# A change to a kernel

A Trainium2 kernel in raw Bass. Each change is traced through the code before it is run; then its result is given, and at the end why.

## The inputs

From the reference program:

~~~python
kernel_name = 'mk_gps_d1_gnn_r8_b9fd58'
~~~

The reference program's inputs, by name, type and shape:

~~~text
x: float32 [1250, 512]
src: int32 [20000]
dst: int32 [20000]
edge_attr_8: float32 [20000, 8]
L0_gnn_Wq: float32 [512, 512]
L0_gnn_bq: float32 [512]
L0_gnn_Wk: float32 [512, 512]
L0_gnn_bk: float32 [512]
L0_gnn_Wv: float32 [512, 512]
L0_gnn_bv: float32 [512]
L0_gnn_Wo: float32 [512, 512]
L0_gnn_bo: float32 [512]
L0_mix_w_qkv: float32 [1536, 512]
L0_mix_w_out: float32 [512, 512]
L0_mix_gamma: float32 [512]
L0_ffn_Wg: float32 [512, 8]
L0_ffn_W1: float32 [8, 512, 1024]
L0_ffn_b1: float32 [8, 1024]
L0_ffn_W2: float32 [8, 1024, 512]
L0_ffn_b2: float32 [8, 512]
~~~

## The kernel

This version passes the check below. Parts that the changes do not touch are left out, as marked.

~~~python
import numpy as np
import concourse.bass as bass
from concourse import mybir
from contextlib import ExitStack
F32, BF16, I32 = mybir.dt.float32, mybir.dt.bfloat16, mybir.dt.int32
ALU, ACT, AX = mybir.AluOpType, mybir.ActivationFunctionType, mybir.AxisListType
P = 128
N, D = 1250, 512
HEADS, DK = 8, 64
E = 20000
NT = (N + P - 1) // P
NPAD = NT * P
LAST = N - (NT - 1) * P
KC = D // P
EPS = 1e-5
EP = 125
ET = E // EP
EG = 4
GROUPS = ET // EG
TURN = 4
KVB = 4
SD = 2
SG = 10
LG = 16
S = 4
ROWS = N + E // S
RT = (ROWS + P - 1) // P
MG = (RT + 3) // 4
REC = 2 + HEADS
BIG = 1e30
NOBODY = 1e6
NONODE = 4096.0
YW = DK + 1
NE, HID = 8, 1024
HC = HID // P
TOPK = 2
XT = (TOPK * N + NE * (P - 1) + NE) // P
HH = HID // 512
NCH = [(0, 512), (512, 512), (1024, N - 1024)]
KB = 1024
class Steps:
    def __init__(self, eng, sem):
        self.eng, self.sem, self.done, self.base, self.k = eng, sem, 0, None, 0
    def link(self, ins):
        ins.then_inc(self.sem, 1)
        self.k += 1
        self.eng.wait_ge(self.sem, self.k + (self.done if self.base is None else self.base))
    def enter(self, n, per_turn):
        self.done += self.k
        self.k, self.per_turn = 0, per_turn
        self.base = n * per_turn + self.done
    def leave(self, turns):
        assert self.k == self.per_turn, self.k
        self.done += turns * self.per_turn
        self.base, self.k = None, 0
def gps_layer(nc, x, src, dst, edge_attr, Wq, bq, Wk, bk, Wv, bv, Wo, bo, w_qkv, w_out, gamma,
              Wg, W1, b1, W2, b2, out):
    ctx = ExitStack()
    with ctx:
        base = ((nc.sbuf_base + 63) // 64) * 64
        def at(name, kb, shape, dt=F32):
            return place(name, shape, dt, base + int(kb * KB))
        def place(name, shape, dt, offset):
            size = int(np.prod(shape[1:])) * mybir.dt.size(dt)
            assert offset + size <= base + 206 * KB, name
            return nc.alloc_sbuf_tensor_at(name, shape, dt, offset=offset)
        def sem(name):
            return ctx.enter_context(nc.semaphore(name))
# ... lines 69 to 89 left out
        X = at("X", 16, [P, NT, D])
# ... lines 91 to 93 left out
        before = at("before", 97, [P, 2, EG, P], BF16)
# ... lines 95 to 113 left out
        parts = at("parts", 174, [P, ET, 2])
# ... lines 115 to 127 left out
        XNT = at("XNT", 36, [P, KC, NPAD])
# ... lines 129 to 132 left out
        raw = at("raw", 56, [P, 12, D])
# ... lines 134 to 136 left out
        QT = at("QT", 56, [P, KC, NPAD])
        qs = [at(f"qs{j}", 76 + 2 * j, [P, D]) for j in range(2)]
        KT = at("KT", 172, [P, KC, NPAD])
        KE = at("KE", 36, [P, NT, D])
        V = at("V", 128, [P, NT, D])
# ... lines 142 to 155 left out
        table = at("table", 6, [P, RT, S, REC])
        YR = at("YR", 44, [P, RT, HEADS, YW])
        kv_at = [148, 166, 184, 16]
        KV = [at(f"KV{b}", kv_at[b], [P, S, 2 * D]) for b in range(KVB)]
        QG = [at(f"QG{b}", kv_at[b] + 16, [P, D]) for b in range(KVB)]
# ... lines 161 to 166 left out
        LT = at("LT", 148, [HEADS, RT * P])
# ... lines 168 to 172 left out
        Y = at("Y", 176, [P, NT + 1, HEADS, YW])
        yden = at("yden", 202, [P, NT, HEADS])
        YN = at("YN", 44, [P, NT, D])
        YT = at("YT", 64, [P, KC, NPAD])
        Wo_s = at("Wo_s", 84, [P, KC, D])
        HT = at("HT", 36, [P, KC, NPAD])
        hn = at("hn", 72, [P, NT, D])
        b1_all = at("b1_all", 156, [P, NE, HID])
        b2_all = at("b2_all", 56, [P, NE, D])
        Wg_s = at("Wg_s", 188, [P, KC, NE])
        rl, rp, rt, both, pos_e, before_t, total_t, upto_t = (
            at(n, 189 + 0.375 * i, [P, NT, NE]) for i, n in enumerate(
# ... lines 185 to 197 left out
        owner_f = at("owner_f", 195.25, [P, XT])
        owner_i = at("owner_i", 195.375, [P, XT], I32)
        owner_slot = at("owner_slot", 195.5, [P, XT], I32)
        owner_need = at("owner_need", 195.625, [P, XT], I32)
        W1_s = at("W1_s", 92, [P, 2, KC * HID])
        W2_s = at("W2_s", 124, [P, 2, HC * D])
        hrow = at("hrow", 36, [P, 2, D])
        hTt = at("hTt", 40, [P, 2, KC, P])
        hid = at("hid", 44, [P, 2, HID])
        yt = at("yt", 52, [P, 2, D])
        hidT = at("hidT", 196, [P, 1, HC, P])
        back = at("back", 36, [P, 4, D])
        psum = ctx.enter_context(nc.psum_tensor("psum", [P, 8, 512], F32))
        bank = [psum[:, i, :] for i in range(8)]
        def bf(b):
            return bank[b][:, 0:256].bitcast(BF16)
        sent_h = nc.dram_tensor("tokens_by_expert", [XT * P, D], F32, kind="Internal").ap()
        got_y = nc.dram_tensor("expert_rows", [XT * P, D], F32, kind="Internal").ap()
        q_dram = nc.dram_tensor("q_rows", [NPAD, D], F32, kind="Internal").ap()
        x_dram = nc.dram_tensor("residual", [NPAD, D], F32, kind="Internal").ap()
        kv_dram = nc.dram_tensor("kv_rows", [NPAD, 2 * D], F32, kind="Internal").ap()
        table_d = nc.dram_tensor("sorted_edges", [RT * P * S, REC], F32, kind="Internal").ap()
        names = """consts edges_in pad_ready x_in empty_ready empty_out onehot_lo_ready loT_psum loT_ready
# ... lines 221 to 224 left out
            std_ready kv_zero idx_ready pv_act logit_ready prob_ready pv_ready y_psum y_copied lt_psum
            lt_done nodes_ready seg_chunk m_back m_scan w_ready w_exp onehot_n_ready yr_scaled
            merge_psum merged yn_ready yt_psum yt_done wo_psum wo_done x_away x_back xs_ready
            lin_psum lin_done zero_ready zero_out den_ready parts_ready experts_in tokens_sent
            th_psum th_ready hid_psum hid_biased hid_ready hidT_psum hidT_ready ye_psum ye_ready
            owners_ready both_ready ranks_psum combined back_zero x_done h_ready ht_psum ht_done
            r_psum r_ready r_exp out_done records_ready act_passed pool_passed""".split()
# ... lines 232 to 234 left out
        sent = [sem(f"sent{j}") for j in range(2)]
        hrow_in = [sem(f"hrow_in{j}") for j in range(2)]
        y_out = [sem(f"y_out{j}") for j in range(2)]
        back_in = [sem(f"back_in{j}") for j in range(4)]
        wts = {n: sem("in_" + n) for n in ("wqkv", "raw", "rawo", "bias", "gamma", "table", "wo", "wg", "b1", "b2")}
        q = type("Semaphores", (), q)
        block = ctx.enter_context(nc.Block())
        def in_turns(eng, step):
            assert GROUPS == TURN * NT
            for g in range(TURN):
                step(g, 0, g, max(0, 2 - g), 0)
            with eng.Fori(1, NT - 1) as n:
                for u in range(TURN):
                    step(n * TURN + u, n, u, 0, 0)
            for g in range(GROUPS - TURN, GROUPS + 2):
                step(g, g // TURN, g % TURN, 0, max(0, 1 + g - GROUPS))
        def apart(eng):
            eng.sem_inc(q.act_passed if eng.engine == mybir.EngineType.Activation else q.pool_passed, 1)
        @block.sync
        def _(sp):
            sp.wait_ge(q.pad_ready, 1)
            sp.dma_start(X[:, 0:NT - 1, :], x[0:(NT - 1) * P, :].rearrange("(t p) d -> p t d", p=P)).then_inc(q.x_in, 16)
            sp.dma_start(X[0:LAST, NT - 1, :], x[(NT - 1) * P:N, :]).then_inc(q.x_in, 16)
            sp.wait_ge(q.pad_ready, 2)
            sp.dma_start(src_i[0:EP, :], src.rearrange("(p t) -> p t", t=ET)).then_inc(q.edges_in, 16)
            sp.dma_start(dst_i[0:EP, :], dst.rearrange("(p t) -> p t", t=ET)).then_inc(q.edges_in, 16)
            sp.dma_start(att[0:EP, :], edge_attr.rearrange("(p t) h -> p (t h)", t=ET)).then_inc(q.edges_in, 16)
            for i, w in enumerate((Wq, Wk, Wv)):
                sp.dma_start(Wqkv[:, i, :, :], w.rearrange("(k p) d -> p k d", p=P)).then_inc(wts["wqkv"], 16)
            def row(to, b, arrived):
                sp.dma_start(to[:, :], b.rearrange("(a d) -> a d", a=1).broadcast_to([P, D])).then_inc(arrived, 16)
            for t, b in ((bias_q, bq), (bias_k, bk), (bias_v, bv), (bias_o, bo)):
                row(t, b, wts["bias"])
            sp.wait_ge(q.empty_ready, 1)
            sp.dma_start(table_d.rearrange("(p r) c -> p (r c)", p=P), empty[:, :, :]).then_inc(q.empty_out, 16)
            sp.wait_ge(q.zero_ready, 1)
            sp.dma_start(sent_h.rearrange("(t p) d -> p t d", p=P), zero_rows[:, :].unsqueeze(1).broadcast_to([P, XT, D])).then_inc(q.zero_out, 16)
            sp.wait_ge(q.empty_out, 16)
            sp.dma_start(raw_o[:, :, :], w_out.rearrange("(g p) d -> p g d", p=P)).then_inc(wts["rawo"], 16)
            with sp.Fori(0, NT) as n:
                for u in range(3):
                    rows = (q_dram if u == 0 else kv_dram).rearrange("(t p) d -> p t d", p=P)[:, bass.ds(n, 1), :] \
                        .rearrange("p a d -> p (a d)")
                    sp.wait_ge(q.send_ready, n * 3 + u + 1)
                    sp.dma_start(rows if u == 0 else rows[:, (u - 1) * D:u * D], send[u % 2][:, :]).then_inc(sent[u % 2], 16)
            sp.dma_start(raw[:, :, :], w_qkv.rearrange("(g p) d -> p g d", p=P)).then_inc(wts["raw"], 16)
            sp.wait_ge(q.places_ready, 1)
            row(gamma_b, gamma, wts["gamma"])
            for j in range(2):
                sp.wait_ge(scat[j], 16 * (ET // 2))
            sp.dma_start(table[:, :, :, :], table_d.rearrange("(t p s) c -> p t (s c)", p=P, s=S)
                         .rearrange("p t (s c) -> p t s c", s=S)).then_inc(wts["table"], 16)
            for i in range(NT):
                sp.wait_ge(q.x_done, i + 1)
                sp.dma_start(x_dram[i * P:(i + 1) * P, :], X[:, i, :]).then_inc(q.x_away, 16)
            sp.wait_ge(q.y_psum, RT)
            sp.dma_start(X[:, :, :], x_dram.rearrange("(t p) d -> p t d", p=P)).then_inc(q.x_back, 16)
            sp.wait_ge(q.merged, RT + 2)
            sp.dma_start(Wo_s[:, :, :], Wo.rearrange("(k p) d -> p k d", p=P)).then_inc(wts["wo"], 16)
            def load_expert(e):
                sp.dma_start(W1_s[:, e % 2, :].rearrange("p (k h) -> p k h", k=KC), W1[e, :, :].rearrange("(k p) h -> p k h", p=P)).then_inc(q.experts_in, 16)
                sp.dma_start(W2_s[:, e % 2, :].rearrange("p (k d) -> p k d", k=HC), W2[e, :, :].rearrange("(k p) d -> p k d", p=P)).then_inc(q.experts_in, 16)
                sp.wait_ge(q.experts_in, 32 * (e + 1))
            load_expert(0)
            load_expert(1)
            sp.wait_ge(q.yn_ready, NT)
            sp.dma_start(b1_all[:, :, :], b1.rearrange("(a e) h -> a e h", a=1).broadcast_to([P, NE, HID])).then_inc(wts["b1"], 16)
            sp.dma_start(Wg_s[:, :, :], Wg.rearrange("(k p) e -> p k e", p=P)).then_inc(wts["wg"], 16)
            sp.wait_ge(q.wo_psum, NT)
            sp.dma_start(b2_all[:, :, :], b2.rearrange("(a e) d -> a e d", a=1).broadcast_to([P, NE, D])).then_inc(wts["b2"], 16)
            sp.wait_ge(q.owners_ready, 1)
            for e in range(2, NE):
                last = sp.value_load(tile_end_i[0:1, e - 2:e - 1], min_val=1, max_val=XT)
                sp.wait_ge(q.ye_psum, last)
                load_expert(e)
            for i in range(NT):
                sp.wait_ge(q.combined, TOPK * (i + 1))
                sp.dma_start(out[i * P:i * P + rows_of(i), :], X[0:rows_of(i), i, :]).then_inc(q.out_done, 16)
            sp.wait_ge(q.out_done, 16 * NT)
        @block.gpsimd
        def _(gp):
# ... lines 316 to 347 left out
            def scatter(n, b, left):
                if left is not None:
                    gp.wait_ge(scat[b], left)
                    apart(gp)
                gp.tensor_copy(stage_i[b][:, :], place_i[:, bass.ds(n * SG, SG)])
                gp.tensor_copy(stage_r[b][:, :, :], records[:, bass.ds(n * SG, SG), :]).then_inc(q.staged, 1)
                gp.wait_ge(q.staged, n + 1)
                apart(gp)
                for j in range(SG):
                    gp.indirect_dma_start(table_d, bass.IndirectOffsetOnAxis(ap=stage_i[b][0:EP, j:j + 1], axis=0),
                                          stage_r[b][0:EP, j, :], None,
                                          bounds_check=RT * P * S - 1, oob_is_err=False).then_inc(scat[b], 16)
# ... lines 360 to 365 left out
            def clear(b):
                gp.memset(QG[b][:, :], 0.0)
                gp.memset(KV[b][:, :, :], 0.0).then_inc(q.kv_zero, 1)
                gp.wait_ge(q.kv_zero, b + 1)
# ... lines 370 to 374 left out
            def gather(t, b):
                gp.tensor_copy(idx[b][:, 0:S], table[:, bass.ds(t, 1), :, 0].rearrange("p a s -> p (a s)"))
                gp.tensor_copy(idx[b][:, S:S + 1], table[:, bass.ds(t, 1), 0, 1]).then_inc(q.idx_ready, 1)
                gp.wait_ge(q.idx_ready, t + 1)
                apart(gp)
                gp.indirect_dma_start(QG[b][:, :], None, q_dram,
                                      bass.IndirectOffsetOnAxis(ap=idx[b][:, S:S + 1], axis=0),
                                      bounds_check=N - 1, oob_is_err=False).then_inc(gath[b], 16)
                for s in range(S):
                    gp.indirect_dma_start(KV[b][:, s, :], None, kv_dram,
                                          bass.IndirectOffsetOnAxis(ap=idx[b][:, s:s + 1], axis=0),
                                          bounds_check=N - 1, oob_is_err=False).then_inc(gath[b], 16)
            for t in range(KVB):
                if t == KVB - 1:
# ... lines 389 to 400 left out
            with gp.Fori(0, RT) as t:
                y = YR[:, bass.ds(t, 1), :, :].rearrange("p a h d -> p (a h) d")
                gp.tensor_tensor(y, y, rowmax[:, bass.ds(t, 1), :].rearrange("p a h -> p (a h)").unsqueeze(2)
                                 .broadcast_to([P, HEADS, YW]), ALU.mult).then_inc(q.yr_scaled, 1)
            gp.wait_ge(q.owners_ready, 1)
            for i in range(NT):
                for k in range(TOPK):
                    gp.indirect_dma_start(sent_h, bass.IndirectOffsetOnAxis(ap=pos_i[:, k, i:i + 1], axis=0), hn[:, i, :], None,
                                          bounds_check=XT * P - 1, oob_is_err=False).then_inc(q.tokens_sent, 16)
            gp.wait_ge(q.tokens_sent, 16 * NT * TOPK)
            def load_rows(i, b):
                gp.dma_start(hrow[:, b, :], sent_h.rearrange("(t p) d -> p t d", p=P)[:, bass.ds(i, 1), :]
                             .rearrange("p a d -> p (a d)")).then_inc(hrow_in[b], 16)
            def store_rows(i, b):
                gp.dma_start(got_y.rearrange("(t p) d -> p t d", p=P)[:, bass.ds(i, 1), :]
                             .rearrange("p a d -> p (a d)"), yt[:, b, :]).then_inc(y_out[b], 16)
            load_rows(0, 0)
            load_rows(1, 1)
            with gp.Fori(0, (XT - 3) // 2) as n:
                for u in range(2):
                    gp.wait_ge(q.th_psum, n * 2 + u + 1)
                    apart(gp)
                    load_rows(n * 2 + u + 2, u)
                    gp.wait_ge(q.ye_ready, n * 2 + u + 3)
                    apart(gp)
                    store_rows(n * 2 + u, u)
            for i in range(XT - 3, XT):
                if i + 2 < XT:
                    gp.wait_ge(q.th_psum, i + 1)
                    load_rows(i + 2, i % 2)
                gp.wait_ge(q.ye_ready, i + 3)
                store_rows(i, i % 2)
            gp.wait_ge(y_out[0], 16 * ((XT + 1) // 2))
            gp.wait_ge(y_out[1], 16 * (XT // 2))
            gp.memset(back[:, :, :], 0.0).then_inc(q.back_zero, 1)
            gp.wait_ge(q.back_zero, 1)
            for m in range(NT * TOPK):
# ... lines 438 to 440 left out
                gp.indirect_dma_start(back[:, m % 4, :], None, got_y, bass.IndirectOffsetOnAxis(ap=pos_i[:, k, i:i + 1], axis=0),
                                      bounds_check=XT * P - 1, oob_is_err=False).then_inc(back_in[m % 4], 16)
        @block.scalar
        def _(act):
            act.wait_ge(q.consts, 1)
            act.wait_ge(q.var_ready, 1)
            act.activation(rstd[:, :], mv[:, :, 1], ACT.Sqrt, bias=eps_c[:, :]).then_inc(q.std_ready, 1)
            def transposed(g, to):
                act.wait_ge(q.tr_psum, g + 1)
                act.copy(to, bank[g % 2][:, :].rearrange("p (a b) -> p a b", a=KC)).then_inc(q.tr_done, 1)
            for i in range(NT):
                transposed(i, XNT[:, :, i * P:(i + 1) * P])
            act.wait_ge(q.tr_done, NT)
            act.copy(XNs[:, :, :], XNT[:, :, 0:P]).then_inc(q.xs_ready, 1)
            def sort_act(g, n, u, first, last):
                if not last:
                    act.wait_ge(q.loT_psum, g + 1)
# ... lines 458 to 500 left out
            def exp_rows(t, b):
                act.wait_ge(q.logit_ready, t + 1)
                act.activation(prob[:, b, :, :], logit[:, b, :, :], ACT.Exp).then_inc(q.prob_ready, 1)
                act.wait_ge(q.prob_ready, t + 1)
                for s in range(SD, S):
                    for h in range(HEADS):
                        val = KV[b][:, s, D + h * DK:D + (h + 1) * DK]
                        a = act.activation(val, val, ACT.Copy, scale=prob[:, b, s, h:h + 1])
                a.then_inc(q.pv_act, 1)
            def copy_rows(t, b):
                act.wait_ge(q.y_psum, t + 1)
                apart(act)
                act.copy(YR[:, bass.ds(t, 1), :, 0:DK],
                         bank[b][:, :].rearrange("p (a h d) -> p a h d", a=1, h=HEADS)).then_inc(q.y_copied, 1)
# ... lines 515 to 520 left out
            for g in range(MG):
                w = min(4 * P, RT * P - 4 * P * g)
                act.wait_ge(q.lt_psum, g + 1)
                act.copy(LT[:, 4 * P * g:4 * P * g + w], bank[g % 2][0:HEADS, 0:w]).then_inc(q.lt_done, 1)
            act.wait_ge(q.w_ready, 1)
            act.activation(rowmax[:, :, :], rowmax[:, :, :], ACT.Exp).then_inc(q.w_exp, 1)
            for i in range(NT):
                act.wait_ge(q.yt_psum, i + 1)
                act.copy(YT[:, :, i * P:(i + 1) * P], bank[i % 2][:, :].rearrange("p (a b) -> p a b", a=KC)).then_inc(q.yt_done, 1)
            act.wait_ge(q.var_ready, 2)
            act.activation(rstd[:, :], mv[:, :, 1], ACT.Sqrt, bias=eps_c[:, :]).then_inc(q.std_ready, 1)
            for i in range(NT):
                act.wait_ge(q.ht_psum, i + 1)
                act.copy(HT[:, :, i * P:(i + 1) * P], bank[i % 2][:, :].rearrange("p (a b) -> p a b", a=KC)).then_inc(q.ht_done, 1)
            act.wait_ge(q.r_ready, 1)
            act.activation(rp[:, :, :], rl[:, :, :], ACT.Exp).then_inc(q.r_exp, 1)
            def copy_tokens(i, b):
                act.wait_ge(q.th_psum, i + 1)
                act.copy(hTt[:, b, :, :], bank[0][:, :].rearrange("p (a b) -> p a b", a=KC)).then_inc(q.th_ready, 1)
            def expert_tile(i, b, last=False):
                act.wait_ge(q.hid_biased, i + 1)
                act.activation(hid[:, b, :], hid[:, b, :], ACT.Gelu_apprx_tanh).then_inc(q.hid_ready, 1)
                if not last:
                    copy_tokens(i + 1, 1 - b)
                act.wait_ge(q.hidT_psum, i + 1)
                act.copy(hidT[:, 0, :, :], psum[:, 3:5, :].rearrange("p a (c n) -> p (a c) n", c=4)).then_inc(q.hidT_ready, 1)
            copy_tokens(0, 0)
            with act.Fori(0, (XT - 1) // 2) as n:
                for u in range(2):
                    expert_tile(n * 2 + u, u)
            expert_tile(XT - 1, (XT - 1) % 2, last=True)
        @block.tensor
        def _(pe):
            pe.wait_ge(q.consts, 1)
            def transpose_tile(g, of):
                if g >= 2:
                    pe.wait_ge(q.tr_done, g - 1)
                for c in range(KC):
                    mm = nc.tensor.transpose(bank[g % 2][:, c * P:(c + 1) * P], of[:, c * P:(c + 1) * P], ident[:, :])
                mm.then_inc(q.tr_psum, 1)
# ... lines 561 to 563 left out
            pe.wait_ge(q.tr_done, NT)
            pe.wait_ge(wts["wqkv"], 48)
            def sort_pe(g, n, u, first, last):
                if not last:
                    pe.wait_ge(q.onehot_lo_ready, g + 1)
# ... lines 569 to 606 left out
            def look_up(g, b):
                for c in range(LG):
                    mm = nc.tensor.matmul(bank[6 + b][:, c * 2 * NT:(c + 1) * 2 * NT],
                                          onehot_loT[:, bass.ds(g * LG + c, 1), :].rearrange("p a b -> p (a b)"),
                                          first_b[:, bass.ds(g * LG + c, 1), :, :].rearrange("p a b c -> p (a b c)"), start=True, stop=True)
                mm.then_inc(q.found_psum, 1)
# ... lines 613 to 622 left out
            def project(u, i, w_of):
                if u >= 2:
                    pe.wait_ge(q.lin_done, u - 1)
                for c in range(KC):
                    mm = nc.tensor.matmul(bank[2 + u % 2][:, :], XNT[:, c, i * P:(i + 1) * P], w_of(c), start=c == 0, stop=c == KC - 1)
                mm.then_inc(q.lin_psum, 1)
# ... lines 629 to 678 left out
            def sum_rows(t, b):
                pe.wait_ge(q.pv_ready, t + 1)
                pe.wait_ge(q.y_copied, t + 1)
                for s in range(S):
                    if s == SD:
                        pe.wait_ge(q.pv_act, t + 1)
                    mm = nc.tensor.matmul(bank[b][:, :], ident[:, :], KV[b][:, s, D:2 * D], start=s == 0, stop=s == S - 1)
                mm.then_inc(q.y_psum, 1)
# ... lines 687 to 707 left out
            def merge(t, j):
                pe.wait_ge(q.onehot_n_ready, t + 1)
                pe.wait_ge(q.yr_scaled, t + 1)
                pe.wait_ge(q.merged, t + 1)
                for b in range(2):
                    for h in range(2):
                        mm = nc.tensor.matmul(bank[4 * (j % 2) + 2 * b + h][:, 0:4 * YW], onehot_n[:, j, b * P:(b + 1) * P],
                                              YR[:, bass.ds(t, 1), 4 * h:4 * h + 4, :].rearrange("p a h d -> p (a h d)"),
                                              start=True, stop=True)
                mm.then_inc(q.merge_psum, 1)
# ... lines 718 to 736 left out
            for i in range(NT):
# ... lines 738 to 742 left out
                mm.then_inc(q.ht_psum, 1)
            pe.wait_ge(wts["wg"], 16)
            pe.wait_ge(q.wo_done, NT)
            pe.wait_ge(q.ht_done, NT)
# ... lines 747 to 751 left out
            nc.tensor.matmul(bank[3][:, 0:NT * NE], low_f[:, :], both[:, :, :].rearrange("p t e -> p (t e)"), start=True, stop=True)
            nc.tensor.matmul(bank[4][:, 0:NT * NE], ones_f[:, :], both[:, :, :].rearrange("p t e -> p (t e)"), start=True, stop=True).then_inc(q.ranks_psum, 1)
            pe.wait_ge(q.owners_ready, 1)
            def transpose_tokens(b, count):
                pe.wait_ge(hrow_in[b], count)
                for c in range(KC):
                    mm = nc.tensor.transpose(bank[0][:, c * P:(c + 1) * P], hrow[:, b, c * P:(c + 1) * P], ident[:, :])
                mm.then_inc(q.th_psum, 1)
            def up(i, b):
                slot = pe.value_load(owner_slot[0:1, bass.ds(i, 1)], min_val=0, max_val=1)
                need = pe.value_load(owner_need[0:1, bass.ds(i, 1)], min_val=32, max_val=32 * NE)
                pe.wait_ge(q.experts_in, need)
                pe.wait_ge(q.th_ready, i + 1)
                for h in range(HH):
                    for c in range(KC):
                        mm = nc.tensor.matmul(bank[1 + h][:, :], hTt[:, b, c, :],
                                              W1_s[:, bass.ds(slot, 1), c * HID + h * 512:c * HID + (h + 1) * 512].rearrange("p a n -> p (a n)"),
                                              start=c == 0, stop=c == KC - 1)
                mm.then_inc(q.hid_psum, 1)
                return slot
            def down(i, b):
                slot = pe.value_load(owner_slot[0:1, bass.ds(i, 1)], min_val=0, max_val=1)
                pe.wait_ge(q.hidT_ready, i + 1)
                pe.wait_ge(q.ye_ready, i + 1)
                for c in range(HC):
                    mm = nc.tensor.matmul(bank[5 + b][:, :], hidT[:, 0, c, :],
                                          W2_s[:, bass.ds(slot, 1), c * D:(c + 1) * D].rearrange("p a n -> p (a n)"),
                                          start=c == 0, stop=c == HC - 1)
                mm.then_inc(q.ye_psum, 1)
            def transpose_hidden(i, b):
                pe.wait_ge(q.hid_ready, i + 1)
                for c in range(HC):
                    mm = nc.tensor.transpose(bank[3 + c // 4][:, (c % 4) * P:(c % 4 + 1) * P], hid[:, b, c * P:(c + 1) * P], ident[:, :])
                mm.then_inc(q.hidT_psum, 1)
# ... lines 786 to 805 left out
        def _(dve):
            v = Steps(dve, q.dve)
            V_ = nc.vector
            def norm_stats(of):
                for i in range(NT):
                    v.link(V_.bn_stats(stats[:, :], of(i)))
                    v.link(V_.bn_aggr(mv[:, i, :], stats[:, :]))
# ... lines 813 to 832 left out
            def send_rows(n, u):
                dve.wait_ge(q.unit_psum, n * 3 + u + 1)
                if not (isinstance(n, int) and n == 0 and u < 2):
                    dve.wait_ge(sent[u % 2], (n * 32, n * 16, n * 32 + 16)[u])
                V_.tensor_tensor(send[u % 2][:, :], bank[6 + u % 2][:, :], (bias_q, bias_k, bias_v)[u][:, :], ALU.add).then_inc(q.send_ready, 1)
# ... lines 838 to 902 left out
            def q_finish(i):
                dve.wait_ge(q.q_exp, i + 1)
                t = qs[i % 2][:, :].rearrange("p (h d) -> p h d", h=HEADS)
                v.link(V_.tensor_reduce(qsum[:, :], t, AX.X, ALU.add))
                v.link(V_.reciprocal(qrec[:, :], qsum[:, :]))
                v.link(V_.tensor_scalar(qrec[:, :], qrec[:, :], DK ** -0.5, None, ALU.mult))
                V_.tensor_tensor(t, t, qrec[:, :].unsqueeze(2).broadcast_to([P, HEADS, DK]), ALU.mult).then_inc(q.q_ready, 1)
# ... lines 910 to 944 left out
            def mix_finish(i):
                dve.wait_ge(q.mixstd_ready, i + 1)
                v.link(V_.reciprocal(rstd[:, i:i + 1], rstd[:, i:i + 1]))
                m = mixo[i % 2][:, :]
                V_.tensor_scalar(m, bank[2 + i % 3][:, :], mv[:, i, 0:1], rstd[:, i:i + 1], ALU.subtract, ALU.mult).then_inc(q.mix_copied, 1)
                dve.wait_ge(q.mix_copied, i + 1)
                v.link(V_.tensor_tensor(m, m, gamma_b[:, :], ALU.mult))
                V_.tensor_tensor(X[:, i, :], X[:, i, :], m, ALU.add).then_inc(q.x_done, 1)
                dve.wait_ge(q.x_done, i + 1)
# ... lines 954 to 962 left out
            def multiply(b, arrived):
                dve.wait_ge(gath[b], arrived)
                k = KV[b][:, :, 0:D]
                v.link(V_.tensor_tensor(k, k, QG[b][:, :].unsqueeze(1).broadcast_to([P, S, D]), ALU.mult))
            def logits(t, b):
                k, lg = KV[b][:, :, 0:D], logit[:, b, :, :]
                rm = rowmax[:, bass.ds(t, 1), :].rearrange("p a h -> p (a h)")
                v.link(V_.tensor_reduce(lg, k.rearrange("p s (h d) -> p s h d", h=HEADS), AX.X, ALU.add))
                v.link(V_.scalar_tensor_tensor(lg, lg, DK ** -0.5, table[:, bass.ds(t, 1), :, 2:REC]
                                               .rearrange("p a s h -> p (a s) h"), ALU.mult, ALU.add))
                v.link(V_.tensor_reduce(rm, lg.rearrange("p s h -> p h s"), AX.X, ALU.max))
                v.link(V_.tensor_scalar(rowfloor[:, :], rm, -BIG / 10, None, ALU.max))
                V_.tensor_tensor(lg, lg, rowfloor[:, :].unsqueeze(1).broadcast_to([P, S, HEADS]), ALU.subtract).then_inc(q.logit_ready, 1)
            def weigh(t, b):
                dve.wait_ge(q.prob_ready, t + 1)
                p, val = prob[:, b, :, :], KV[b][:, :, D:2 * D].rearrange("p s (h d) -> p s h d", h=HEADS)
                V_.tensor_tensor(val[:, 0:SD], val[:, 0:SD], p[:, 0:SD].unsqueeze(3).broadcast_to([P, SD, HEADS, DK]), ALU.mult).then_inc(q.pv_ready, 1)
                V_.tensor_reduce(YR[:, bass.ds(t, 1), :, DK].rearrange("p a h -> p (a h)"), p.rearrange("p s h -> p h s"),
                                 AX.X, ALU.add).then_inc(q.den_ready, 1)
# ... lines 982 to 1016 left out
            def node_onehot(t, j):
                V_.tensor_scalar(onehot_n[:, j, :], iota256[:, :], node_off[:, bass.ds(t, 1)], None, ALU.is_equal).then_inc(q.onehot_n_ready, 1)
            def block_of(t):
                return dve.value_load(block_i[0:1, bass.ds(t, 1)], min_val=0, max_val=NT - 1)
            def add_rows(t, j, blk):
                dve.wait_ge(q.merged, t + 2)
                dve.wait_ge(q.merge_psum, t + 1)
                y = Y[:, bass.ds(blk, 2), :, :].rearrange("p a (g h) d -> p (a g) (h d)", g=2)
                V_.tensor_tensor(y, y, psum[:, 4 * j:4 * j + 4, 0:4 * YW], ALU.add).then_inc(q.merged, 1)
# ... lines 1026 to 1057 left out
            def over(a):
                return a[:, :].unsqueeze(2).broadcast_to([P, NT, NE])
# ... lines 1060 to 1107 left out
            v.link(V_.tensor_scalar(owner_f[:, :], owner_f[:, :], NE - 1.0, None, ALU.min))
            v.link(V_.tensor_copy(owner_i[:, :], owner_f[:, :]))
            v.link(V_.tensor_scalar(owner_slot[:, :], owner_i[:, :], 1, None, ALU.bitwise_and))
            v.link(V_.tensor_scalar(owner_f[:, :], owner_f[:, :], 32.0, 32.0, ALU.mult, ALU.add))
            v.link(V_.tensor_copy(owner_need[:, :], owner_f[:, :]))
            dve.nop().then_inc(q.owners_ready, 1)
            dve.wait_ge(wts["b1"], 16)
            dve.wait_ge(wts["b2"], 16)
            dve.nop().then_inc(q.ye_ready, 2)
            def hidden_bias(i, b):
                e = dve.value_load(owner_i[0:1, bass.ds(i, 1)], min_val=0, max_val=NE - 1)
                dve.wait_ge(q.hid_psum, i + 1)
                V_.tensor_tensor(hid[:, b, :], psum[:, 1:3, :].rearrange("p a n -> p (a n)"),
                                 b1_all[:, bass.ds(e, 1), :].rearrange("p a n -> p (a n)"), ALU.add).then_inc(q.hid_biased, 1)
            def result_bias(i, b, stored):
                e = dve.value_load(owner_i[0:1, bass.ds(i, 1)], min_val=0, max_val=NE - 1)
                if stored is not None:
                    dve.wait_ge(y_out[b], stored)
                dve.wait_ge(q.ye_psum, i + 1)
                V_.tensor_tensor(yt[:, b, :], bank[5 + b][:, :], b2_all[:, bass.ds(e, 1), :].rearrange("p a n -> p (a n)"),
                                 ALU.add).then_inc(q.ye_ready, 1)
            hidden_bias(0, 0)
            for i in range(1, 3):
                hidden_bias(i, i % 2)
                result_bias(i - 1, (i - 1) % 2, None)
            with dve.Fori(0, (XT - 3) // 2) as n:
                for u in range(2):
                    hidden_bias(n * 2 + u + 3, 1 - u)
                    result_bias(n * 2 + u + 2, u, n * 16 + 16)
            result_bias(XT - 1, (XT - 1) % 2, 16 * ((XT - 1) // 2))
            for m in range(NT * TOPK):
                i, k = divmod(m, TOPK)
                r = rows_of(i)
# ... lines 1141 to 1143 left out
                V_.scalar_tensor_tensor(X[0:r, i, :], back[0:r, m % 4, :], gate[0:r, k, i:i + 1], X[0:r, i, :],
                                        ALU.mult, ALU.add).then_inc(q.combined, 1)
def rows_of(i):
    return P if i < NT - 1 else LAST
_INS = ["x", "src", "dst", "edge_attr_8", "L0_gnn_Wq", "L0_gnn_bq", "L0_gnn_Wk", "L0_gnn_bk", "L0_gnn_Wv", "L0_gnn_bv",
        "L0_gnn_Wo", "L0_gnn_bo", "L0_mix_w_qkv", "L0_mix_w_out", "L0_mix_gamma", "L0_ffn_Wg", "L0_ffn_W1", "L0_ffn_b1",
        "L0_ffn_W2", "L0_ffn_b2"]
def kernel(**inputs):
# ... lines 1152 to 1155 left out
    for name in _INS:
        a = np.ascontiguousarray(inputs[name])
        arrays[f"in_{name}"] = a
        args.append(nc.dram_tensor(f"in_{name}", a.shape, mybir.dt.from_np(a.dtype), kind="ExternalInput").ap())
    args.append(nc.dram_tensor("out_x", (N, D), F32, kind="ExternalOutput").ap())
# ... lines 1161 to 1164 left out
~~~

## The check

Each version is built for the chip and then run in the instruction-level simulator with its race detector on. The run must end, and the outputs must be finite and agree with the reference within bounds. A version can fail by a data race, a semaphore race, a deadlock, NaN or inf, wrong values, a read of memory that it has not written, or a refusal by the build. The simulator fills memory that was never written with NaN and refuses most reads of bytes that still belong to an earlier tile.

## Change 1, to the kernel above

~~~diff
--- before.py
+++ after.py
@@ -3,6 +3,7 @@
 from concourse import mybir
 from contextlib import ExitStack
 F32, BF16, I32 = mybir.dt.float32, mybir.dt.bfloat16, mybir.dt.int32
+F32R = mybir.dt.float32r
 ALU, ACT, AX = mybir.AluOpType, mybir.ActivationFunctionType, mybir.AxisListType
 P = 128
 N, D = 1250, 512
@@ -177,8 +178,8 @@
         Wo_s = at("Wo_s", 84, [P, KC, D])
         HT = at("HT", 36, [P, KC, NPAD])
         hn = at("hn", 72, [P, NT, D])
-        b1_all = at("b1_all", 156, [P, NE, HID])
-        b2_all = at("b2_all", 56, [P, NE, D])
+        b1_s = at("b1_s", 6, [P, 2, HID])
+        b2_s = at("b2_s", 189, [P, 2, D])
         Wg_s = at("Wg_s", 188, [P, KC, NE])
         rl, rp, rt, both, pos_e, before_t, total_t, upto_t = (
             at(n, 189 + 0.375 * i, [P, NT, NE]) for i, n in enumerate(
@@ -199,13 +200,17 @@
         owner_i = at("owner_i", 195.375, [P, XT], I32)
         owner_slot = at("owner_slot", 195.5, [P, XT], I32)
         owner_need = at("owner_need", 195.625, [P, XT], I32)
-        W1_s = at("W1_s", 92, [P, 2, KC * HID])
-        W2_s = at("W2_s", 124, [P, 2, HC * D])
+        W1_s = at("W1_s", 124, [P, 2, 2, KC * HID], F32R)
+        W1_raw = at("W1_raw", 124, [P, 2, 2, KC * HID])
+        W2_s = at("W2_s", 60, [P, 2, 2, HC * D], F32R)
+        W2_raw = at("W2_raw", 60, [P, 2, 2, HC * D])
         hrow = at("hrow", 36, [P, 2, D])
-        hTt = at("hTt", 40, [P, 2, KC, P])
-        hid = at("hid", 44, [P, 2, HID])
-        yt = at("yt", 52, [P, 2, D])
-        hidT = at("hidT", 196, [P, 1, HC, P])
+        hTt = at("hTt", 40, [P, 2, 2, KC, P], F32R)
+        hTt_f = at("hTt_f", 40, [P, 2, 2, KC, P])
+        hid = at("hid", 48, [P, 2, HID])
+        yt = at("yt", 56, [P, 2, D])
+        hidT = at("hidT", 196, [P, 2, HC, P], F32R)
+        hidT_f = at("hidT_f", 196, [P, 2, HC, P])
         back = at("back", 36, [P, 4, D])
         psum = ctx.enter_context(nc.psum_tensor("psum", [P, 8, 512], F32))
         bank = [psum[:, i, :] for i in range(8)]
@@ -225,7 +230,7 @@
             std_ready kv_zero idx_ready pv_act logit_ready prob_ready pv_ready y_psum y_copied lt_psum
             lt_done nodes_ready seg_chunk m_back m_scan w_ready w_exp onehot_n_ready yr_scaled
             merge_psum merged yn_ready yt_psum yt_done wo_psum wo_done x_away x_back xs_ready
-            lin_psum lin_done zero_ready zero_out den_ready parts_ready experts_in tokens_sent
+            lin_psum lin_done zero_ready zero_out den_ready parts_ready weights_split th_high hidT_high tokens_sent
             th_psum th_ready hid_psum hid_biased hid_ready hidT_psum hidT_ready ye_psum ye_ready
             owners_ready both_ready ranks_psum combined back_zero x_done h_ready ht_psum ht_done
             r_psum r_ready r_exp out_done records_ready act_passed pool_passed""".split()
@@ -235,8 +240,10 @@
         sent = [sem(f"sent{j}") for j in range(2)]
         hrow_in = [sem(f"hrow_in{j}") for j in range(2)]
         y_out = [sem(f"y_out{j}") for j in range(2)]
+        w1_in, w2_in, b1_in, b2_in, cast = (
+            [sem(f"{n}{j}") for j in range(2)] for n in ("w1_in", "w2_in", "b1_in", "b2_in", "high_parts"))
         back_in = [sem(f"back_in{j}") for j in range(4)]
-        wts = {n: sem("in_" + n) for n in ("wqkv", "raw", "rawo", "bias", "gamma", "table", "wo", "wg", "b1", "b2")}
+        wts = {n: sem("in_" + n) for n in ("wqkv", "raw", "rawo", "bias", "gamma", "table", "wo", "wg")}
         q = type("Semaphores", (), q)
         block = ctx.enter_context(nc.Block())
         def in_turns(eng, step):
@@ -291,22 +298,36 @@
             sp.dma_start(X[:, :, :], x_dram.rearrange("(t p) d -> p t d", p=P)).then_inc(q.x_back, 16)
             sp.wait_ge(q.merged, RT + 2)
             sp.dma_start(Wo_s[:, :, :], Wo.rearrange("(k p) d -> p k d", p=P)).then_inc(wts["wo"], 16)
-            def load_expert(e):
-                sp.dma_start(W1_s[:, e % 2, :].rearrange("p (k h) -> p k h", k=KC), W1[e, :, :].rearrange("(k p) h -> p k h", p=P)).then_inc(q.experts_in, 16)
-                sp.dma_start(W2_s[:, e % 2, :].rearrange("p (k d) -> p k d", k=HC), W2[e, :, :].rearrange("(k p) d -> p k d", p=P)).then_inc(q.experts_in, 16)
-                sp.wait_ge(q.experts_in, 32 * (e + 1))
-            load_expert(0)
-            load_expert(1)
+            def load_up(e):
+                sp.dma_start(W1_raw[:, (e + 1) % 2, 1, :].rearrange("p (k h) -> p k h", k=KC),
+                             W1[e, :, :].rearrange("(k p) h -> p k h", p=P)).then_inc(w1_in[e % 2], 16)
+            def load_down(e):
+                sp.dma_start(W2_raw[:, (e + 1) % 2, 1, :].rearrange("p (k d) -> p k d", k=HC),
+                             W2[e, :, :].rearrange("(k p) d -> p k d", p=P)).then_inc(w2_in[e % 2], 16)
+            def load_bias(to, b, e, arrived):
+                sp.dma_start(to[:, (e + 1) % 2, :], b[e:e + 1, :].broadcast_to([P, b.shape[1]])).then_inc(arrived[e % 2], 16)
+            load_down(0)
+            load_up(1)
+            for e in range(2):
+                load_bias(b1_s, b1, e, b1_in)
             sp.wait_ge(q.yn_ready, NT)
-            sp.dma_start(b1_all[:, :, :], b1.rearrange("(a e) h -> a e h", a=1).broadcast_to([P, NE, HID])).then_inc(wts["b1"], 16)
+            load_up(0)
             sp.dma_start(Wg_s[:, :, :], Wg.rearrange("(k p) e -> p k e", p=P)).then_inc(wts["wg"], 16)
-            sp.wait_ge(q.wo_psum, NT)
-            sp.dma_start(b2_all[:, :, :], b2.rearrange("(a e) d -> a e d", a=1).broadcast_to([P, NE, D])).then_inc(wts["b2"], 16)
             sp.wait_ge(q.owners_ready, 1)
+            for e in range(2):
+                load_bias(b2_s, b2, e, b2_in)
+            sp.wait_ge(q.tokens_sent, 16 * NT * TOPK)
+            load_down(1)
             for e in range(2, NE):
                 last = sp.value_load(tile_end_i[0:1, e - 2:e - 1], min_val=1, max_val=XT)
+                sp.wait_ge(q.hid_psum, last)
+                load_up(e)
+                sp.wait_ge(q.hid_biased, last)
+                load_bias(b1_s, b1, e, b1_in)
                 sp.wait_ge(q.ye_psum, last)
-                load_expert(e)
+                load_down(e)
+                sp.wait_ge(q.ye_ready, last + 2)
+                load_bias(b2_s, b2, e, b2_in)
             for i in range(NT):
                 sp.wait_ge(q.combined, TOPK * (i + 1))
                 sp.dma_start(out[i * P:i * P + rows_of(i), :], X[0:rows_of(i), i, :]).then_inc(q.out_done, 16)
@@ -407,29 +428,23 @@
                 for k in range(TOPK):
                     gp.indirect_dma_start(sent_h, bass.IndirectOffsetOnAxis(ap=pos_i[:, k, i:i + 1], axis=0), hn[:, i, :], None,
                                           bounds_check=XT * P - 1, oob_is_err=False).then_inc(q.tokens_sent, 16)
-            gp.wait_ge(q.tokens_sent, 16 * NT * TOPK)
-            def load_rows(i, b):
-                gp.dma_start(hrow[:, b, :], sent_h.rearrange("(t p) d -> p t d", p=P)[:, bass.ds(i, 1), :]
-                             .rearrange("p a d -> p (a d)")).then_inc(hrow_in[b], 16)
-            def store_rows(i, b):
-                gp.dma_start(got_y.rearrange("(t p) d -> p t d", p=P)[:, bass.ds(i, 1), :]
-                             .rearrange("p a d -> p (a d)"), yt[:, b, :]).then_inc(y_out[b], 16)
-            load_rows(0, 0)
-            load_rows(1, 1)
-            with gp.Fori(0, (XT - 3) // 2) as n:
-                for u in range(2):
-                    gp.wait_ge(q.th_psum, n * 2 + u + 1)
-                    apart(gp)
-                    load_rows(n * 2 + u + 2, u)
-                    gp.wait_ge(q.ye_ready, n * 2 + u + 3)
-                    apart(gp)
-                    store_rows(n * 2 + u, u)
-            for i in range(XT - 3, XT):
-                if i + 2 < XT:
-                    gp.wait_ge(q.th_psum, i + 1)
-                    load_rows(i + 2, i % 2)
-                gp.wait_ge(q.ye_ready, i + 3)
-                store_rows(i, i % 2)
+            def split(e, n, parts, raw, width):
+                b, half = (e + 1) % 2, width // 2
+                for j in range(2):
+                    o = slice(j * half, (j + 1) * half)
+                    gp.dma_start(parts[:, b, 0, o], raw[:, b, 1, o]).then_inc(cast[j], 16)
+                for j in range(2):
+                    o = slice(j * half, (j + 1) * half)
+                    gp.wait_ge(cast[j], 16 * (n + 1))
+                    i = gp.tensor_tensor(parts[:, b, 1, o], raw[:, b, 1, o], raw[:, b, 0, o], ALU.subtract)
+                i.then_inc(q.weights_split, 1)
+            for e in range(NE):
+                gp.wait_ge(b1_in[e % 2], 16 * (e // 2 + 1))
+                gp.wait_ge(w1_in[e % 2], 16 * (e // 2 + 1))
+                split(e, 2 * e, W1_s, W1_raw, KC * HID)
+                gp.wait_ge(b2_in[e % 2], 16 * (e // 2 + 1))
+                gp.wait_ge(w2_in[e % 2], 16 * (e // 2 + 1))
+                split(e, 2 * e + 1, W2_s, W2_raw, HC * D)
             gp.wait_ge(y_out[0], 16 * ((XT + 1) // 2))
             gp.wait_ge(y_out[1], 16 * (XT // 2))
             gp.memset(back[:, :, :], 0.0).then_inc(q.back_zero, 1)
@@ -534,21 +549,42 @@
                 act.copy(HT[:, :, i * P:(i + 1) * P], bank[i % 2][:, :].rearrange("p (a b) -> p a b", a=KC)).then_inc(q.ht_done, 1)
             act.wait_ge(q.r_ready, 1)
             act.activation(rp[:, :, :], rl[:, :, :], ACT.Exp).then_inc(q.r_exp, 1)
-            def copy_tokens(i, b):
+            def load_rows(i, b):
+                act.dma_start(hrow[:, b, :], sent_h.rearrange("(t p) d -> p t d", p=P)[:, bass.ds(i, 1), :]
+                              .rearrange("p a d -> p (a d)")).then_inc(hrow_in[b], 16)
+            def store_rows(i, b):
+                act.wait_ge(q.ye_ready, i + 3)
+                apart(act)
+                act.dma_start(got_y.rearrange("(t p) d -> p t d", p=P)[:, bass.ds(i, 1), :]
+                              .rearrange("p a d -> p (a d)"), yt[:, b, :]).then_inc(y_out[b], 16)
+            def tokens_high(i, b, more=True):
                 act.wait_ge(q.th_psum, i + 1)
-                act.copy(hTt[:, b, :, :], bank[0][:, :].rearrange("p (a b) -> p a b", a=KC)).then_inc(q.th_ready, 1)
-            def expert_tile(i, b, last=False):
+                if more:
+                    apart(act)
+                    load_rows(i + 2, b)
+                act.copy(hTt[:, b, 0, :, :], bank[0][:, :].rearrange("p (a b) -> p a b", a=KC)).then_inc(q.th_high, 1)
+            def hidden(i, b):
                 act.wait_ge(q.hid_biased, i + 1)
                 act.activation(hid[:, b, :], hid[:, b, :], ACT.Gelu_apprx_tanh).then_inc(q.hid_ready, 1)
-                if not last:
-                    copy_tokens(i + 1, 1 - b)
                 act.wait_ge(q.hidT_psum, i + 1)
-                act.copy(hidT[:, 0, :, :], psum[:, 3:5, :].rearrange("p a (c n) -> p (a c) n", c=4)).then_inc(q.hidT_ready, 1)
-            copy_tokens(0, 0)
-            with act.Fori(0, (XT - 1) // 2) as n:
+                act.copy(hidT[:, 0, :, :], psum[:, 3:5, :].rearrange("p a (c n) -> p (a c) n", c=4)).then_inc(q.hidT_high, 1)
+            act.wait_ge(q.tokens_sent, 16 * NT * TOPK)
+            load_rows(0, 0)
+            load_rows(1, 1)
+            tokens_high(0, 0)
+            tokens_high(1, 1)
+            hidden(0, 0)
+            with act.Fori(0, (XT - 5) // 2) as n:
                 for u in range(2):
-                    expert_tile(n * 2 + u, u)
-            expert_tile(XT - 1, (XT - 1) % 2, last=True)
+                    tokens_high(n * 2 + u + 2, u)
+                    hidden(n * 2 + u + 1, 1 - u)
+                    store_rows(n * 2 + u, u)
+            for i in range(XT - 5, XT):
+                if i + 2 < XT:
+                    tokens_high(i + 2, i % 2, more=i + 4 < XT)
+                if i + 1 < XT:
+                    hidden(i + 1, (i + 1) % 2)
+                store_rows(i, i % 2)
         @block.tensor
         def _(pe):
             pe.wait_ge(q.consts, 1)
@@ -757,26 +793,31 @@
                 for c in range(KC):
                     mm = nc.tensor.transpose(bank[0][:, c * P:(c + 1) * P], hrow[:, b, c * P:(c + 1) * P], ident[:, :])
                 mm.then_inc(q.th_psum, 1)
+            def three_passes(to, high, low, w_of, n):
+                for c in range(n):
+                    for k, (x_of, part) in enumerate(((high, 0), (high, 1), (low, 0))):
+                        mm = nc.tensor.matmul(to, x_of(c), w_of(c, part), start=c == k == 0, stop=c == n - 1 and k == 2)
+                return mm
             def up(i, b):
                 slot = pe.value_load(owner_slot[0:1, bass.ds(i, 1)], min_val=0, max_val=1)
-                need = pe.value_load(owner_need[0:1, bass.ds(i, 1)], min_val=32, max_val=32 * NE)
-                pe.wait_ge(q.experts_in, need)
+                need = pe.value_load(owner_need[0:1, bass.ds(i, 1)], min_val=1, max_val=2 * NE)
+                pe.wait_ge(q.weights_split, need)
                 pe.wait_ge(q.th_ready, i + 1)
                 for h in range(HH):
-                    for c in range(KC):
-                        mm = nc.tensor.matmul(bank[1 + h][:, :], hTt[:, b, c, :],
-                                              W1_s[:, bass.ds(slot, 1), c * HID + h * 512:c * HID + (h + 1) * 512].rearrange("p a n -> p (a n)"),
-                                              start=c == 0, stop=c == KC - 1)
+                    mm = three_passes(bank[1 + h][:, :], lambda c: hTt[:, b, 0, c, :], lambda c: hTt[:, b, 1, c, :],
+                                      lambda c, part: W1_s[:, bass.ds(slot, 1), part, c * HID + h * 512:c * HID + (h + 1) * 512]
+                                      .rearrange("p a n -> p (a n)"), KC)
                 mm.then_inc(q.hid_psum, 1)
                 return slot
             def down(i, b):
                 slot = pe.value_load(owner_slot[0:1, bass.ds(i, 1)], min_val=0, max_val=1)
+                need = pe.value_load(owner_need[0:1, bass.ds(i, 1)], min_val=1, max_val=2 * NE)
+                pe.wait_ge(q.weights_split, need + 1)
                 pe.wait_ge(q.hidT_ready, i + 1)
                 pe.wait_ge(q.ye_ready, i + 1)
-                for c in range(HC):
-                    mm = nc.tensor.matmul(bank[5 + b][:, :], hidT[:, 0, c, :],
-                                          W2_s[:, bass.ds(slot, 1), c * D:(c + 1) * D].rearrange("p a n -> p (a n)"),
-                                          start=c == 0, stop=c == HC - 1)
+                mm = three_passes(bank[5 + b][:, :], lambda c: hidT[:, 0, c, :], lambda c: hidT[:, 1, c, :],
+                                  lambda c, part: W2_s[:, bass.ds(slot, 1), part, c * D:(c + 1) * D]
+                                  .rearrange("p a n -> p (a n)"), HC)
                 mm.then_inc(q.ye_psum, 1)
             def transpose_hidden(i, b):
                 pe.wait_ge(q.hid_ready, i + 1)
@@ -1108,32 +1149,52 @@
             v.link(V_.tensor_scalar(owner_f[:, :], owner_f[:, :], NE - 1.0, None, ALU.min))
             v.link(V_.tensor_copy(owner_i[:, :], owner_f[:, :]))
             v.link(V_.tensor_scalar(owner_slot[:, :], owner_i[:, :], 1, None, ALU.bitwise_and))
-            v.link(V_.tensor_scalar(owner_f[:, :], owner_f[:, :], 32.0, 32.0, ALU.mult, ALU.add))
+            v.link(V_.tensor_scalar(owner_slot[:, :], owner_slot[:, :], 0, None, ALU.is_equal))
+            v.link(V_.tensor_scalar(owner_f[:, :], owner_f[:, :], 2.0, 1.0, ALU.mult, ALU.add))
             v.link(V_.tensor_copy(owner_need[:, :], owner_f[:, :]))
             dve.nop().then_inc(q.owners_ready, 1)
-            dve.wait_ge(wts["b1"], 16)
-            dve.wait_ge(wts["b2"], 16)
             dve.nop().then_inc(q.ye_ready, 2)
+            def tokens_low(i, b):
+                dve.wait_ge(q.th_high, i + 1)
+                V_.tensor_tensor(hTt[:, b, 1, :, :], bank[0][:, :].rearrange("p (a b) -> p a b", a=KC), hTt_f[:, b, 0, :, :],
+                                 ALU.subtract).then_inc(q.th_ready, 1)
             def hidden_bias(i, b):
-                e = dve.value_load(owner_i[0:1, bass.ds(i, 1)], min_val=0, max_val=NE - 1)
+                slot = dve.value_load(owner_slot[0:1, bass.ds(i, 1)], min_val=0, max_val=1)
                 dve.wait_ge(q.hid_psum, i + 1)
                 V_.tensor_tensor(hid[:, b, :], psum[:, 1:3, :].rearrange("p a n -> p (a n)"),
-                                 b1_all[:, bass.ds(e, 1), :].rearrange("p a n -> p (a n)"), ALU.add).then_inc(q.hid_biased, 1)
+                                 b1_s[:, bass.ds(slot, 1), :].rearrange("p a n -> p (a n)"), ALU.add).then_inc(q.hid_biased, 1)
+            def hidden_low(i):
+                dve.wait_ge(q.hidT_high, i + 1)
+                V_.tensor_tensor(hidT[:, 1, :, :], psum[:, 3:5, :].rearrange("p a (c n) -> p (a c) n", c=4), hidT_f[:, 0, :, :],
+                                 ALU.subtract).then_inc(q.hidT_ready, 1)
             def result_bias(i, b, stored):
-                e = dve.value_load(owner_i[0:1, bass.ds(i, 1)], min_val=0, max_val=NE - 1)
+                slot = dve.value_load(owner_slot[0:1, bass.ds(i, 1)], min_val=0, max_val=1)
                 if stored is not None:
                     dve.wait_ge(y_out[b], stored)
                 dve.wait_ge(q.ye_psum, i + 1)
-                V_.tensor_tensor(yt[:, b, :], bank[5 + b][:, :], b2_all[:, bass.ds(e, 1), :].rearrange("p a n -> p (a n)"),
+                V_.tensor_tensor(yt[:, b, :], bank[5 + b][:, :], b2_s[:, bass.ds(slot, 1), :].rearrange("p a n -> p (a n)"),
                                  ALU.add).then_inc(q.ye_ready, 1)
+            tokens_low(0, 0)
             hidden_bias(0, 0)
+            tokens_low(1, 1)
+            hidden_low(0)
             for i in range(1, 3):
                 hidden_bias(i, i % 2)
+                tokens_low(i + 1, (i + 1) % 2)
                 result_bias(i - 1, (i - 1) % 2, None)
-            with dve.Fori(0, (XT - 3) // 2) as n:
+                hidden_low(i)
+            with dve.Fori(0, (XT - 5) // 2) as n:
                 for u in range(2):
                     hidden_bias(n * 2 + u + 3, 1 - u)
+                    tokens_low(n * 2 + u + 4, u)
                     result_bias(n * 2 + u + 2, u, n * 16 + 16)
+                    hidden_low(n * 2 + u + 3)
+            for i in range(XT - 2, XT):
+                hidden_bias(i, i % 2)
+                if i + 1 < XT:
+                    tokens_low(i + 1, (i + 1) % 2)
+                result_bias(i - 1, (i - 1) % 2, 16 * ((i - 1) // 2))
+                hidden_low(i)
             result_bias(XT - 1, (XT - 1) % 2, 16 * ((XT - 1) // 2))
             for m in range(NT * TOPK):
                 i, k = divmod(m, TOPK)
~~~

### Trace

1. Hunks in order.
- F32R alias.
- b1_all and b2_all become two-slot b1_s (6 KB) and b2_s (189 KB).
- W1_s, W2_s, hTt, hid, yt and hidT get new sizes or places; F32 views share the F32R bytes.
- experts_in and the b1 and b2 entries of wts become weights_split, w1_in, w2_in, b1_in, b2_in and cast; th_high and hidT_high are added.
- SP loads per matrix.
- GpSimd loses row loads and stores and gains `split`.
- ScalarE gains row loads and stores and is reordered.
- TensorE multiplies in three passes.
- VectorE changes owner_slot and owner_need and gains tokens_low and hidden_low.

2. Constants: XT = 3524 // 128 = 27, NT = 10, KC = 4, HC = 8. Places in KB: hrow 36–40, hTt 40–48, hid 48–56, yt 56–60, W2_s 60–124, W1_s 124–188, Wg_s 188, b2_s 189–193, hidT 196–204. These do not meet one another, and 204 is below 206. b1_s is 6–14, below X at 16.

3. Do the early loads hit live bytes? Expert e uses slot (e+1)%2. load_down(0) writes 108–124 and load_up(1) 140–156 after `merged`, RT+2; the earlier code wrote 92–156 at that point. load_up(0) writes 172–188 after yn_ready, where b1_all (156–188) was written. load_down(1) writes 76–92, where hn (72–92) lives, and `sp.wait_ge(q.tokens_sent, 16 * NT * TOPK)` closes that. b1_s lies over `table` (49·160 B = 7840 B, up to 13.66). The rows of `table` feed logits, which precede merging on VectorE, so the `merged` wait covers the printed reads.

4. b2_s covers 189–193. The eight router tiles occupy 189–192 and are temporary before owners_ready, for which SP waits. The names between 192 and 195.25, perhaps gate and pos_i, are in omitted lines, so 192–193 cannot be settled here.

5. Is the cast legal? `gp.dma_start(parts[:, b, 0, o], raw[:, b, 1, o])` goes F32 to F32R. The Trainium skill's DMA page says that a float32r destination always casts and that casts belong to SWDGE, which GpSimd issues. SP loads through the F32 view and so needs no cast. The subtraction reads and writes SBUF only, so GpSimd may run it.

6. split counts: n = 2e and 2e+1, each adding 16 to both cast[0] and cast[1]; waits are 16, 32, …, 256. Each half of part 1 is overwritten only after its own cast has been waited for. The last subtraction increments weights_split: 1 after W1 of expert 0, 2 after W2. owner_need = 2e+1, so up waits 1 and down waits 2; for expert 7 they are 15 and 16, within the bounds 1 to 16. owner_slot becomes `is_equal` 0 of the low bit: expert 0 gives 1, which agrees with (e+1)%2.

7. Slot reuse. For e = 2 SP waits hid_psum at tile_end of expert 0, then load_up(2); GpSimd waits w1_in[0] ≥ 32 before casting into part 0. All up matmuls of expert 0 are then over. load_down waits ye_psum, b1 waits hid_biased, and b2 waits ye_ready at last + 2, which result_bias of tile last−1 gives because the nop adds 2. Each load uses a semaphore of its own parity, and its predecessor was consumed through weights_split.

8. Who orders bias arrivals with VectorE, now that both waits are removed? `gp.wait_ge(b1_in[e % 2], …)` precedes the W1 split, and hidden_bias follows hid_psum, which follows weights_split. b2 goes the same way through need + 1 and ye_psum. Closed.

9. ScalarE trips. Start: rows 0, 1; tokens 0 (loads row 2), tokens 1 (row 3), hidden 0. Loop of 11, i = 0..21: tokens i+2, hidden i+1, store i; the last has tokens 23 (row 25), hidden 22, store 21. Tail: i = 22 takes tokens 24 and loads row 26; i = 23 and 24 take tokens 25 and 26 without a load; hidden reaches 26 at i = 25; stores end at 26. All 27 are covered once, with the right parity.

10. VectorE trips. tokens_low 0, hidden_bias 0, tokens_low 1, hidden_low 0; then i = 1, 2; loop 11 times up to hidden_bias 24, tokens_low 25, result 23, hidden_low 24; the tail does 25 and 26. `stored`: result 2 waits 16 on y_out[0] (store 0); result 23 waits 176 (11 odd stores, 1..21); result 24 waits 192 (0..22); result 26 waits 208 (0..24). All are exact.

11. Can these two lock each other? Store 0 waits ye_ready 3, from result_bias 0. Before it VectorE needs hidden_bias 1 and tokens_low 2, whose th_high 3 ScalarE gave before hidden 1. result_bias 0 precedes hidden_low 1, and needs down(0), which needs hidden_low 0. No cycle between them. ScalarE now takes tokens 1 before the first Gelu, so TensorE must transpose tokens 1 before hidden 0. TensorE's call order is in omitted lines. An order with tokens a tile ahead, up(i+1), tokens i+2, down(i), satisfies every wait; the other order is not shown.

12. PSUM. Bank 0: ScalarE reads, then VectorE after th_high, and th_ready now comes from the later reader. up(i) waits for it, so a transposition issued after up(i) meets neither reader. Banks 3 and 4: hidT_ready now comes from hidden_low, and down(i) waits for it. The single hidT buffer was overwritten on hidT_psum alone before, so transposition i+1 must already stand after down(i); the same order protects banks and both parts of hidT. The PSUM page makes concurrent reads of one bank a collision; the chains th_high and hidT_high exclude them.

13. Three passes: `start=c == k == 0` is true only for c = 0, k = 0; stop is at the last c, k = 2. high·high, high·low and low·high are summed, so precision is near fp32. Each group has its bank to itself. All matmul operands are F32R, written by rounding producers. tokens_low has one PSUM input and one SBUF input, which VectorE may take.

14. hrow: row i+2 loads after th_psum i+1, into a buffer already transposed. The first load waits tokens_sent, which also ends HT's use of 36–56. `back` at 36–44 follows both y_out waits, so hrow and hTt are dead.

15. No fault appears in the printed lines. The riskiest new access is VectorE's second read of banks 0, 3 and 4, closed by `.then_inc(q.th_ready, 1)` and `.then_inc(q.hidT_ready, 1)` moving to VectorE. What remains open is 192–193 KB and TensorE's call order. The forecast is a pass.

Verdict before the run: it passes the check (chance of passing: 75 in 100).

### Result

The version read memory that it had not written, or went out of bounds.

~~~text
RuntimeError: Attempt to read data for sbuf tensor W1_raw_201 (id: 158) accessed memory that's potentially conflicting with
  - W1_s_200 (line 67, 
~~~

## Trying a fix

The message refuses a read through `W1_raw_201` (id 158 is its own) of bytes conflicting with `W1_s_200`. Line 67 belongs to the latter: with the F32R line added, it is the `alloc_sbuf_tensor_at` line in `place`. The message is cut after it. In `split`, the cast writes part 0 through `parts`, that is `W1_s`; the subtraction then reads that part as `raw[:, b, 0, o]`. The wait on `cast[j]` orders the two but does not change whose bytes they are. The change's second tensors at the same place set this off. The read needs the writer's tensor, viewed as F32. Loads and reads of part 1 can keep `raw`, so no unrounded write enters the F32R tensor. `W2_raw`, `hTt_f` and `hidT_f` make the same slip.

~~~diff
--- before.py
+++ after.py
@@ -207,9 +207,7 @@
         hrow = at("hrow", 36, [P, 2, D])
         hTt = at("hTt", 40, [P, 2, 2, KC, P], F32R)
-        hTt_f = at("hTt_f", 40, [P, 2, 2, KC, P])
         hid = at("hid", 48, [P, 2, HID])
         yt = at("yt", 56, [P, 2, D])
         hidT = at("hidT", 196, [P, 2, HC, P], F32R)
-        hidT_f = at("hidT_f", 196, [P, 2, HC, P])
         back = at("back", 36, [P, 4, D])
         psum = ctx.enter_context(nc.psum_tensor("psum", [P, 8, 512], F32))
@@ -437,5 +435,5 @@
                     o = slice(j * half, (j + 1) * half)
                     gp.wait_ge(cast[j], 16 * (n + 1))
-                    i = gp.tensor_tensor(parts[:, b, 1, o], raw[:, b, 1, o], raw[:, b, 0, o], ALU.subtract)
+                    i = gp.tensor_tensor(parts[:, b, 1, o], raw[:, b, 1, o], parts[:, b, 0, o].bitcast(F32), ALU.subtract)
                 i.then_inc(q.weights_split, 1)
             for e in range(NE):
@@ -1157,5 +1155,5 @@
             def tokens_low(i, b):
                 dve.wait_ge(q.th_high, i + 1)
-                V_.tensor_tensor(hTt[:, b, 1, :, :], bank[0][:, :].rearrange("p (a b) -> p a b", a=KC), hTt_f[:, b, 0, :, :],
+                V_.tensor_tensor(hTt[:, b, 1, :, :], bank[0][:, :].rearrange("p (a b) -> p a b", a=KC), hTt[:, b, 0, :, :].bitcast(F32),
                                  ALU.subtract).then_inc(q.th_ready, 1)
             def hidden_bias(i, b):
@@ -1166,5 +1164,5 @@
             def hidden_low(i):
                 dve.wait_ge(q.hidT_high, i + 1)
-                V_.tensor_tensor(hidT[:, 1, :, :], psum[:, 3:5, :].rearrange("p a (c n) -> p (a c) n", c=4), hidT_f[:, 0, :, :],
+                V_.tensor_tensor(hidT[:, 1, :, :], psum[:, 3:5, :].rearrange("p a (c n) -> p (a c) n", c=4), hidT[:, 0, :, :].bitcast(F32),
                                  ALU.subtract).then_inc(q.hidT_ready, 1)
             def result_bias(i, b, stored):
~~~

Each part 0 is now read through the tensor that wrote it, and part 1 is read through `raw` before `parts` overwrites it. The bitcast keeps four-byte elements, so shapes, counts and space stay unchanged. The risks are conflicts judged by whole tensors instead of bytes, and faults hidden so far: a live tile in 192–193 KB under `b2_s`, or TensorE's unprinted call order. A pass is more likely than not. Chance of passing: 72 in 100.

The patched version passed the check.

The run confirms that reading each high part through the tensor that wrote it cures the fault for the check; the patched version was not run on a chip. By the code it does the same operations on the same bytes as before, so the patch only quiets the check. It adds no wait and gives up no overlap or part of the change. `W1_raw` and `W2_raw` stay for part 1, which SP writes and GpSimd reads under those names. The `tokens_low` and `hidden_low` hunks were not tested alone.

## Why change 1 failed

The deciding rule is in the check's text: the simulator refuses most reads of bytes that still belong to an earlier tile. Before the change `W1_s`, `W2_s`, `hTt` and `hidT` were each written and read under one name.

`gp.wait_ge(cast[j], 16 * (n + 1))` already orders the read; the Trainium skill's DMA page says that the full increment means the data has landed.

On a chip. Only the checker objects to this; by the code and the pages no harm to the result on a chip follows (not run).

The trace in hindsight. Step 6 stopped short. It followed the `cast` counts through `split` and wrote that each half of part 1 "is overwritten only after its own cast has been waited for", but never asked under which name `raw[:, b, 0, o]` had been written. Step 1 had noted "F32 views share the F32R bytes", and step 2 left the pairs out when it said that the places "do not meet one another". Two `at(...)` calls make two tensors, not views, so step 1's "views" and step 5's "SP loads through the F32 view" were false.

The printed code shows it: no line writes part 0 as `W1_raw` or `W2_raw`.

Step 13 made the same omission: it checked which memories `tokens_low` reads, while `hTt_f[:, b, 0, :, :]` had been written only as `hTt`. Older overlaps such as `raw` and `QT` at 56 reuse space in turn and show nothing about reading through a second name. Step 15 was therefore false in saying that no fault appears in the printed lines. The loop counts of steps 9 and 10 and the semaphore values of step 6 hold. The passing run showed no second fault, so the two points that step 15 left open did not fail the check.

To carry over. When a change allocates two tensors at one address and uses both for the same data, for example to get two dtypes, list for each read the name under which those bytes were last written; this checker refuses most reads through the other name even when semaphores order them.
